# A change to a kernel

A Trainium2 kernel in raw Bass. Each change is traced through the code before it is run; then its result is given, and at the end why.

## The inputs

From the reference program:

~~~python
kernel_name = 'mk_adj_preln_d2_adj_r2_b9e55c'
~~~

The reference program's inputs, by name, type and shape:

~~~text
x: float32 [5120, 64]
adj: float32 [5120, 5120]
L0_gnn_W_u: float32 [64, 64]
L0_gnn_diag_u: float32 [2048]
L0_gnn_par_u: float32 [2]
L0_gnn_W_i: float32 [64, 64]
L0_gnn_diag_i: float32 [3072]
L0_gnn_par_i: float32 [2]
L0_gnn_ln_gamma: float32 [64]
L0_gnn_ln_beta: float32 [64]
L1_gnn_W: float32 [64, 128]
~~~

## The kernel

This version passes the check below. Parts that the changes do not touch are left out, as marked.

~~~python
from contextlib import ExitStack
import concourse.bass as bass
from concourse import mybir
F32 = mybir.dt.float32
ALU = mybir.AluOpType
ACT = mybir.ActivationFunctionType
AX = mybir.AxisListType.X
P = 128
HALF = 64
BLK = 32
EPS = 1e-5
def gnn_kernel(nc, x, adj, w_u, diag_u, par_u, w_i, diag_i, par_i, gamma, beta, w_l1, out):
    N, E = x.shape
    N_USERS = diag_u.shape[0]
    assert E == HALF and w_l1.shape[0] == E
    TILES = N // P
    Q = 4
    GW = Q * P
    GROUPS = N // GW
    CW = 512
    CC = CW // P
    SW = CW // 4
    SUPER = N // (2 * CW)
    TURNS = GROUPS * CC + 1
    BANKS = GROUPS // 2
    CHUNKS = TILES // 8
    CT = 8
    QUARTER = N // 4
    UW = 256
    UNITS = QUARTER // UW
    UC = UW // BLK
    assert CC == Q and UNITS * 2 == GROUPS and CW == 2 * UW and N_USERS % (CT * P) == 0
    with ExitStack() as ctx:
        def sb(name, shape):
            return ctx.enter_context(nc.sbuf_tensor(name, shape, F32))
        def bank(name):
            return ctx.enter_context(nc.psum_tensor(name, [P, 512], F32))
        def sem(name):
            return ctx.enter_context(nc.semaphore(name))
        turned = sb("turned", [P, GROUPS, Q, CW])
        striped = sb("striped", [P, 2, Q, CW])
        unit_in = turned[:, :, :, :].rearrange("p (s a) q c -> p s (a q c)", s=UNITS).rearrange(
            "p s (b c) -> p s b c", c=UW)
        last_in = striped[:, :, :, :].rearrange("p a q c -> p (a q c)").rearrange(
            "p (b c) -> p b c", c=UW)
        unit_t = sb("unit_t", [P, 2, UC, GW])
        turned_t = unit_t[:, 0, :, :].rearrange("p (s c) r -> p s c r", s=2)
        strip_t = unit_t[:, 1, :, :].rearrange("p (s c) r -> p s c r", s=2)
        work = sb("work", [P, 3 * TILES * E])
        cen, sq, h0 = (work[:, i * TILES * E:(i + 1) * TILES * E].rearrange("p (t e) -> p t e", e=E)
                       for i in range(3))
# ... lines 52 to 55 left out
        e_sb = sb("e_sb", [P, TILES, E])
        f_sb = e_sb
        hT = sb("hT", [P, BANKS, GW])
        junk = hT[:, 1:5, :]
        degp = sb("degp", [P, 2 * SUPER, TILES])
        rdeg = sb("rdeg", [P, TILES])
        h0T = unit_t[:, 0, 0, :].rearrange("p (j r) -> p j r", j=Q)
# ... lines 63 to 70 left out
        t_sb = sb("t_sb", [P, CC, 2, E])
# ... lines 72 to 87 left out
        after = 0
        def place(n):
            nonlocal after
            after += n
            assert after <= 2 * TILES * E
            return work[:, after - n:after]
# ... lines 94 to 99 left out
        H = [bank(f"H{b}") for b in range(BANKS)]
        TT = bank("TT")
        TA = [bank("TA0"), bank("TA1")]
# ... lines 103 to 108 left out
        turned_full = [sem(f"turned_full{R}") for R in range(GROUPS)]
# ... lines 110 to 112 left out
        unit_full = [sem(f"unit_full{s}") for s in range(UNITS)]
# ... lines 114 to 137 left out
        res_ready = sem("res_ready")
        blocks_t = sem("blocks_t")
        t_psum = sem("t_psum")
        turn_full = sem("turn_full")
        turned_used = sem("turned_used")
        strip_t_full = sem("strip_t_full")
        strip_used = sem("strip_used")
        shared = sem("shared")
        tT_ready = sem("tT_ready")
        deg_turned = sem("deg_turned")
        deg_striped = sem("deg_striped")
        sum_ready = sem("sum_ready")
# ... lines 150 to 163 left out
        unit_t_full = sem("unit_t_full")
# ... lines 165 to 178 left out
        def both(ap, n):
            return ap.unsqueeze(2).to_broadcast([P, n, E])
        def rows(ap, n):
            return ap.unsqueeze(1).to_broadcast([P, n, E])
        def tiles(k):
            return slice(CT * k, CT * k + CT)
        def strips(eng, g, dst, col, quarter, blocks):
            w = dst.shape[2]
            cols = slice(col + g * quarter, col + g * quarter + w) if isinstance(col, int) \
                else bass.ds(col + g * quarter, w)
            return eng.dma_start(dst[BLK * g:BLK * g + BLK, :, :], a_strip[:, blocks, cols])
        def group_blocks(R):
            n = GW // BLK
            return slice(n * R, n * R + n) if isinstance(R, int) else bass.ds(R * n, n)
        def turn(R, c):
            return R * CC + c + (1 if R or c >= 2 else 0)
        block = ctx.enter_context(nc.Block())
        @block.sync
        def _(sp):
            for k in range(CHUNKS):
                sp.dma_start(xs[:, tiles(k), :], x_v[:, tiles(k), :]).then_inc(x_full[k], 16)
            def load_turned(R, col):
                sp.dma_start(turned[:, R, :, :], a_panel[R][:, :, col]).then_inc(turned_full[R], 16)
            def load_striped(R, col):
                sp.dma_start(striped[:, R % 2, :, :], a_panel[R][:, :, col]).then_inc(striped_full[R % 2], 16)
            order = [2, 10, 10, 10, 10, 10, 10, 10, 10, 10]
            for R in range(GROUPS):
                for r in range(order[R - 1] if R else 0, order[R]):
                    if r < GROUPS:
# ... lines 208 to 239 left out
            for R in range(GROUPS):
                if R < GROUPS - 1:
                    sp.wait_ge(strip_t_full, (SUPER - 1) * GROUPS + R)
                    for g in range(2):
                        strips(sp, g, strip_in[:, (R + 1) % 2, :, :], (2 * SUPER - 1) * CW, SW,
                               group_blocks(R + 1)).then_inc(strip_full[(R + 1) % 2], 16)
                if R == 0:
                    for g in range(2):
                        strips(sp, g, last_in, (UNITS - 1) * UW, QUARTER, group_blocks(GROUPS - 1))\
                            .then_inc(last_full, 16)
                if R % 2:
                    m = R // 2
                    sp.wait_ge(blocks_t, (SUPER - 1) * TILES + Q * (R + 1))
                    for g in range(2):
                        strips(sp, g, unit_in[:, m, :, :], m * UW, QUARTER, group_blocks(0))\
                            .then_inc(unit_full[m], 16)
            def load_units(R, n=UNITS):
                for v in range(n):
                    sp.wait_ge(unit_t_full, R * (2 * UNITS) + (2 * (v + 1) - 2 * UNITS))
                    for g in range(2):
                        strips(sp, g, unit_in[:, v, :, :], v * UW, QUARTER, group_blocks(R))\
                            .then_inc(unit_full[v], 16)
            with sp.Fori(1, GROUPS - 1) as R:
                load_units(R)
            load_units(GROUPS - 1, UNITS - 1)
            for s in range(2):
                sp.wait_ge(stored[s], 16 * (GROUPS // 2))
        @block.gpsimd
        def _(pool):
            pool.memset(ident[:, :], 0.0).then_inc(ident_step, 1)
            pool.memset(zero_w[:, :], 0.0).then_inc(zeros_ready, 1)
            pool.memset(hT[:, 0, :], 0.0).then_inc(zeros_ready, 1)
            pool.memset(center[:, :], 0.0).then_inc(ident_step, 1)
            pool.wait_ge(ident_step, 2)
            pool.affine_select(out=ident[:, :], in_=ident[:, :], compare_op=ALU.not_equal, fill=1.0,
                               base=0, pattern=[[-1, P]], channel_multiplier=1).then_inc(ident_step, 1)
            pool.wait_ge(late_full, 16 * 7)
            for k in range(CHUNKS):
                pool.wait_ge(h0_ready, k + 1)
                pool.tensor_tensor(res[:, tiles(k), :], xs[:, tiles(k), :], h0[:, tiles(k), :], ALU.add)\
                    .then_inc(pool_chain, 1)
                pool.wait_ge(pool_chain, k + 1)
                pool.tensor_tensor(res[:, tiles(k), :], res[:, tiles(k), :], rows(bet[:, :], CT), ALU.add)\
                    .then_inc(res_ready, 1)
            for b in range(3, BANKS):
                pool.wait_ge(cr_ready, 2 * b + 2)
                pool.tensor_tensor(cen[:, tiles(b), :], cen[:, tiles(b), :], res[:, tiles(b), :], ALU.add)\
                    .then_inc(c1_pool, 1)
            pool.wait_ge(x1_mean_ready, 1)
            pool.wait_ge(c1_pool, BANKS - 3)
            for b in range(BANKS):
                pool.tensor_tensor(xs[:, tiles(b), :], cen[:, tiles(b), :], both(x1_mean[:, tiles(b)], CT), ALU.add)\
                    .then_inc(x1_ready, 1)
            pool.wait_ge(x1_ready, CHUNKS)
            pool.wait_ge(f_ready, CHUNKS)
            for u in range(2):
                pool.tensor_copy(stage[:, u, :, :], f_sb[:, Q * u:Q * u + Q, :]).then_inc(stage_ready, 1)
            def store(R, u):
                pool.wait_ge(obuf_ready, R + 1)
                t = slice(Q * R, Q * R + Q) if isinstance(R, int) else bass.ds(R * Q, Q)
                pool.dma_start(out_v[:, t, :], obuf[:, u, :, :]).then_inc(stored[u], 16)
            with pool.Fori(0, GROUPS // 2 - 1) as it:
                for u in range(2):
                    store(it * 2 + u, u)
                    pool.wait_ge(fT_psum, it * 2 + (u + 1))
                    pool.tensor_copy(stage[:, u, :, :], f_sb[:, bass.ds(it * (2 * Q) + (2 + u) * Q, Q), :])\
                        .then_inc(stage_ready, 1)
            for u in range(2):
                store(GROUPS - 2 + u, u)
        @block.tensor
        def _(pe):
# ... lines 311 to 337 left out
            def share_turned(R, q):
                return pe.matmul(TT[0:HALF, :], e_sb[:, Q * R + q, :], turned[:, R, q, :],
                                 start=(R == 0 and q == 0), stop=(R == GROUPS - 1 and q == Q - 1),
                                 skip_group_check=True)
            def share_striped(R, q):
                return pe.matmul(TT[HALF:P, :], e_sb[:, Q * R + q, :], striped[:, R % 2, q, :],
                                 start=(R == 0 and q == 0), stop=(R == GROUPS - 1 and q == Q - 1),
                                 skip_group_check=True)
            def wait_loads(i1, R):
                pe.wait_ge(turned_full[R], i1 * 16)
                pe.wait_ge(striped_full[R % 2], (i1 - 1) * (16 * UNITS) + (16 * (R // 2) + 16))
            def share(i1, R):
                wait_loads(i1, R)
                for q in range(Q):
                    share_turned(R, q)
                    mm = share_striped(R, q)
                mm.then_inc(shared, Q)
            def turn_blocks(i, R, c):
                k = turn(R, c)
                if k >= 2:
                    pe.wait_ge(turn_full, i * TURNS + (k - 1))
                for q in range(Q):
                    mm = pe.transpose(TA[k % 2][:, q * P:(q + 1) * P],
                                      turned[:, R, q, c * P:(c + 1) * P], ident[:, :])
                mm.then_inc(blocks_t, 1)
            def add_turned(R, c):
                a = HALF * (R % 2)
                mm = pe.matmul(H[R // 2][a:a + HALF, :], t_sb[:, c, 0, :], turned_t[:, R % 2, c, :],
                               start=False, stop=False, skip_group_check=True)
                if c == CC - 1:
                    mm.then_inc(turned_used, 1)
            def add_strip(R, c, last):
                a = HALF * (R % 2)
                mm = pe.matmul(H[R // 2][a:a + HALF, :], t_sb[:, c, 1, :], strip_t[:, R % 2, c, :],
                               start=False, stop=last and c == CC - 1, skip_group_check=True)
                if c == CC - 1:
                    mm.then_inc(sum_ready if last and R == GROUPS - 1 else strip_used, 1)
            def superpanel(i, last=False):
                for R in range(GROUPS):
                    turn_blocks(i, R, 0)
                    turn_blocks(i, R, 1)
                    if R == 0:
                        pe.wait_ge(tT_ready, i * 2 + 2)
                        pe.wait_ge(turn_full, i * TURNS + 1)
                        for c in range(CC):
                            mm = pe.transpose(TA[0][:, c * P:(c + 1) * P], tT[:, c * P:(c + 1) * P],
                                              ident[:, :])
                        mm.then_inc(t_psum, 1)
                    else:
                        pe.wait_ge(turn_full, i * TURNS + (turn(R - 1, CC - 1) + 1))
                        if R > 1:
                            pe.wait_ge(strip_t_full, i * GROUPS + (R - 1))
                        for c in range(CC):
                            add_turned(R - 1, c)
                            if R > 1:
                                add_strip(R - 2, c, last)
                    turn_blocks(i, R, 2)
                    turn_blocks(i, R, 3)
                    if R and not last:
                        share(i + 2, R - 1)
                pe.wait_ge(turn_full, i * TURNS + TURNS)
                pe.wait_ge(strip_t_full, i * GROUPS + (GROUPS - 1))
                for c in range(CC):
                    add_turned(GROUPS - 1, c)
                    add_strip(GROUPS - 2, c, last)
                pe.wait_ge(strip_t_full, i * GROUPS + GROUPS)
                if last:
                    for c in range(CC):
                        add_strip(GROUPS - 1, c, last)
                else:
                    wait_loads(i + 2, GROUPS - 1)
                    for c in range(CC):
                        add_strip(GROUPS - 1, c, last)
                        share_turned(GROUPS - 1, c)
                    for q in range(Q):
                        mm = share_striped(GROUPS - 1, q)
                    mm.then_inc(shared, Q)
# ... lines 415 to 453 left out
            def group_out_t(R1, u):
                pe.wait_ge(stage_ready, R1)
                if not (isinstance(R1, int) and R1 == 1):
                    pe.wait_ge(fT_ready, R1 - 1)
                for j in range(2):
                    mm = pe.transpose(TA[0][:, j * P:(j + 1) * P],
                                      stage[:, u, 2 * j:2 * j + 2, :].rearrange("p t e -> p (t e)"),
                                      ident[:, :])
                mm.then_inc(fT_psum, 1)
            def group_out(R1, u):
                pe.wait_ge(fT_ready, R1)
                pe.wait_ge(nT_ready, R1)
                if not (isinstance(R1, int) and R1 == 1):
                    pe.wait_ge(o2_ready, R1 - 1)
                for j in range(2):
                    pe.matmul(TA[1][:, j * P:(j + 1) * P], fT[:, u, j, :], w1T[:, :], start=True, stop=True)
                for q in range(Q):
                    mm = pe.matmul(TA[1][:, (Q + q) * E:(Q + q + 1) * E], nT[:, u, q * P:(q + 1) * P],
                                   w2T[:, :], start=True, stop=True)
                mm.then_inc(out_psum, 1)
            def group_b(R, u, first=False):
                for v in range(UNITS):
                    m = R * UNITS + v
                    if v == 0 and not first:
                        pe.wait_ge(nT_ready, R - 1)
                    for c in range(UC):
                        if c % (UC // 2) == 0:
                            pe.wait_ge(unit_t_full, m * 2 + (1 + c // (UC // 2)))
                        a = HALF * (c % 2)
                        mm = pe.matmul(H[u][a:a + HALF, :], f_cols[:, UC * v + c, :],
                                       unit_t[:, (UNITS * u + v) % 2, c, :], start=(v == 0 and c < 2),
                                       stop=(v == UNITS - 1 and c >= UC - 2), skip_group_check=True)
                    mm.then_inc(unit_used, 1)
                    if v == 1:
                        group_out_t(R + 1, u)
                    if v == 3 and not (isinstance(R, int) and R == 0):
                        group_out(R, 1 - u)
            pe.wait_ge(fcols_dve, 1)
            pe.wait_ge(fcols_act, 1)
            group_b(0, 0, first=True)
            group_b(1, 1, first=True)
# ... lines 495 to 499 left out
        def _(act):
# ... lines 501 to 517 left out
            def degrees(i2, R, q0, n, first=False):
                for q in range(q0, q0 + n):
                    if not first or R:
                        act.wait_ge(deg_striped, Q * R + q - (Q - 1) if first else i2 * (TILES // 2) + (Q * R + q - (Q - 1)))
                    place = degp[:, i2 + 1, Q * R + q:Q * R + q + 1] if isinstance(i2, int) else \
                        degp[:, bass.ds(i2 + 1, 1), Q * R + q:Q * R + q + 1].rearrange("p a b -> p (a b)")
                    act.activation(junk[:, q, :], striped[:, R % 2, q, :], ACT.Copy, accum_out=place)\
                        .then_inc(deg_striped, 1)
            def to_sbuf(i, R, c):
                k = turn(R, c)
                act.wait_ge(blocks_t, i * TILES + (CC * R + c + 1))
                if c == 0 and R >= 2:
                    act.wait_ge(turned_used, i * GROUPS + (R - 1))
                act.copy(turned_t[:, R % 2, c, :], TA[k % 2][:, :]).then_inc(turn_full, 1)
            def superpanel(i, last=False):
                act.wait_ge(shared, i * TILES + TILES)
                act.copy(tT[0:HALF, :], TT[0:HALF, :]).then_inc(tT_ready, 1)
                act.copy(tT[HALF:P, :].rearrange("p (c g k) -> p g c k", g=4, c=CC),
                         TT[HALF:P, :].rearrange("p (g c k) -> p g c k", g=4, c=CC)).then_inc(tT_ready, 1)
                for R in range(GROUPS):
                    to_sbuf(i, R, 0)
                    to_sbuf(i, R, 1)
                    if R == 0:
                        act.wait_ge(t_psum, i + 1)
                        act.copy(t_sb[:, :, :, :], TA[0][:, :].rearrange("p (c w e) -> p c w e", c=CC, w=2))\
                            .then_inc(turn_full, 1)
                    elif not last:
                        act.wait_ge(striped_full[(R - 1) % 2], i * (16 * UNITS) + (16 * UNITS + 16 * ((R - 1) // 2) + 16))
                        degrees(i * 2 + 2, R - 1, 0, 2)
                    to_sbuf(i, R, 2)
                    to_sbuf(i, R, 3)
                    if R and not last:
                        degrees(i * 2 + 2, R - 1, 2, 2)
                    if not (last and R == GROUPS - 1):
                        if R:
                            act.wait_ge(strip_t_full, i * GROUPS + R)
                        for g in range(2, 4):
                            strips(act, g, strip_in[:, (R + 1) % 2, :, :],
                                   i * (2 * CW) + (CW if R < GROUPS - 1 else 3 * CW), SW,
                                   group_blocks((R + 1) % GROUPS)).then_inc(strip_full[(R + 1) % 2], 16)
                    if last and R == 0:
                        act.wait_ge(shared, SUPER * TILES)
                        act.wait_ge(deg_striped, SUPER * TILES)
                        for g in range(2, 4):
                            strips(act, g, last_in, (UNITS - 1) * UW, QUARTER, group_blocks(GROUPS - 1))\
                                .then_inc(last_full, 16)
                    if last and R % 2:
                        act.wait_ge(blocks_t, i * TILES + CC * (R + 1))
                        act.wait_ge(deg_turned, SUPER * TILES)
                        for g in range(2, 4):
                            strips(act, g, unit_in[:, R // 2, :, :], R // 2 * UW, QUARTER, group_blocks(0))\
                                .then_inc(unit_full[R // 2], 16)
                if not last:
                    act.wait_ge(striped_full[(GROUPS - 1) % 2], i * (16 * UNITS) + 2 * 16 * UNITS)
                    degrees(i * 2 + 2, GROUPS - 1, 0, Q)
# ... lines 573 to 596 left out
            act.wait_ge(hvar_ready, 1)
            act.activation(s2[:, :], s1[:, :], ACT.Sqrt).then_inc(hstd_ready, 1)
            for v in range(2):
                act.wait_ge(unit_t_full, 2 * (v + 1))
                for g in range(2, 4):
                    strips(act, g, unit_in[:, v, :, :], v * UW, QUARTER, group_blocks(1)).then_inc(unit_full[v], 16)
            for b in range(BANKS):
                if b < 3:
# ... lines 605 to 613 left out
                    cp = act.copy(f_cols[BLK * g:BLK * g + BLK, :, :].rearrange("p (a q) e -> p a q e", q=4)[:, :, q, :],
                                  f_sb[BLK * q:BLK * q + BLK, 10 * g:10 * g + 10, :])
            cp.then_inc(fcols_act, 1)
            def group_b(R, u, loads=UNITS, first=False):
                for v in range(UNITS):
                    if (2 if isinstance(R, int) and R == 0 else 0) <= v < loads:
                        act.wait_ge(unit_t_full, R * (2 * UNITS) + 2 * (v + 1))
                        for g in range(2, 4):
                            strips(act, g, unit_in[:, v, :, :], v * UW, QUARTER, group_blocks(R + 1))\
                                .then_inc(unit_full[v], 16)
                    if v == 2:
                        act.wait_ge(fT_psum, R + 1)
                        if not first:
                            act.wait_ge(out_psum, R - 1)
                        act.copy(fT[:, u, :, :], TA[0][:, 0:2 * P].rearrange("p (j r) -> p j r", j=2))\
                            .then_inc(fT_ready, 1)
                act.wait_ge(unit_used, R * UNITS + UNITS)
                act.copy(nT[:, u, :], H[u][:, :]).then_inc(nT_ready, 1)
            group_b(0, 0, first=True)
            group_b(1, 1, first=True)
            with act.Fori(1, GROUPS // 2 - 1) as it:
                group_b(it * 2, 0)
                group_b(it * 2 + 1, 1)
            group_b(GROUPS - 2, 0, loads=UNITS - 1)
            group_b(GROUPS - 1, 1, loads=0)
        @block.vector
        def _(dve):
            chain = [0]
            def link(ins):
                chain[0] += 1
                ins.then_inc(dve_chain, 1)
                dve.wait_ge(dve_chain, chain[0])
            def inverse(t):
                link(dve.reciprocal(rs[:, t], s2[:, t]))
                link(dve.tensor_tensor(sn[:, t], rs[:, t], rs[:, t], ALU.mult))
                link(dve.tensor_tensor(sn[:, t], sn[:, t], s1[:, t], ALU.mult))
                link(dve.tensor_scalar(sn[:, t], sn[:, t], -0.5, 1.5, ALU.mult, ALU.add))
                link(dve.tensor_tensor(rs[:, t], rs[:, t], sn[:, t], ALU.mult))
# ... lines 652 to 655 left out
                dve.memset(w[0:E, E:P], 0.0)
                link(dve.memset(w[E:P, 0:E], 0.0))
            link(dve.tensor_tensor(center[:, :], center[:, :], ident[:, :], ALU.add))
            for k in range(CHUNKS):
                dve.wait_ge(x_full[k], 16)
                dve.tensor_reduce(s1[:, tiles(k)], xs[:, tiles(k), :], AX, ALU.add).then_inc(dve_chain, 1)
            chain[0] += CHUNKS
            dve.wait_ge(dve_chain, chain[0])
# ... lines 664 to 676 left out
            for k in range(CHUNKS):
                dve.scalar_tensor_tensor(h0[:, tiles(k), :], cen[:, tiles(k), :], 0.0, both(rs[:, tiles(k)], CT),
                                         ALU.max, ALU.mult).then_inc(h0_ready, 1)
                if k == 0:
# ... lines 681 to 683 left out
                    NU = N_USERS // P
                    link(dve.tensor_scalar(scale[:, 0:NU], TA[0][:, 0:NU], parp[:, 0:1], None, ALU.mult))
                    dve.tensor_scalar(scale[:, NU:TILES], TA[0][:, NU:TILES], parp[:, 1:2], None, ALU.mult)\
                        .then_inc(consts_ready, 1)
            dve.wait_ge(consts_ready, 1)
            for k in range(CHUNKS):
                dve.wait_ge(hw_psum, k + 1)
                link(dve.tensor_tensor(e_sb[:, tiles(k), :], TA[1][:, :].rearrange("p (t e) -> p t e", t=CT),
                                       both(scale[:, tiles(k)], CT), ALU.mult))
                dve.tensor_tensor(e_sb[:, tiles(k), :], e_sb[:, tiles(k), :], h0[:, tiles(k), :], ALU.add)\
                    .then_inc(e_ready, 1)
            def degrees(i2, i1, R):
                dve.wait_ge(turned_full[R], i1 * 16)
                place = degp[:, i2, Q * R:Q * R + Q] if isinstance(i2, int) else \
                    degp[:, bass.ds(i2, 1), Q * R:Q * R + Q].rearrange("p j q -> p (j q)")
                dve.tensor_reduce(place, turned[:, R, :, :], AX, ALU.add).then_inc(deg_turned, Q)
            def superpanel(i, last=False):
                for R in range(GROUPS):
                    dve.wait_ge(strip_full[R % 2], i * (64 * UNITS) + (64 * (R // 2) + 64))
                    if R >= 2:
                        dve.wait_ge(strip_used, i * GROUPS + (R - 1))
                    elif R == 0:
                        dve.wait_ge(shared, i * TILES + TILES)
                    dve.transpose(strip_t[:, R % 2, :, :].rearrange("p c (b k) -> p b c k", k=BLK),
                                  strip_in[:, R % 2, :, :].rearrange("p b (c k) -> p b c k", k=BLK))\
                        .then_inc(strip_t_full, 1)
                    if R and not last:
                        degrees(i * 2 + 2, i + 2, R - 1)
                if not last:
                    degrees(i * 2 + 2, i + 2, GROUPS - 1)
            for R in range(GROUPS // 2):
                degrees(0, 1, R)
            dve.wait_ge(late_full, 16 * 7)
            link(dve.memset(gam_center[:, P:P + 2], 0.0))
            link(dve.tensor_scalar(gam_center[:, 0:P], center[:, :], gam[:, 0:1], None, ALU.mult))
# ... lines 719 to 732 left out
            link(dve.tensor_copy(w2T[0:E, :], TA[0][0:E, 64:128]))
            link(dve.tensor_copy(w2T[E:P, :], TA[0][E:P, 0:64]))
            dve.tensor_copy(turn_center[:, :], TA[1][:, 0:P + 2]).then_inc(late_ready, 1)
            for R in range(GROUPS // 2, GROUPS):
                degrees(0, 1, R)
            with dve.Fori(0, SUPER - 1) as i:
                superpanel(i)
            superpanel(SUPER - 1, last=True)
            def transpose_half(src, k, half):
                c = slice(half * (UC // 2), (half + 1) * (UC // 2))
                cols = slice(half * (UW // 2), (half + 1) * (UW // 2))
                dve.transpose(unit_t[:, k, c, :].rearrange("p c (b k) -> p b c k", k=BLK),
                              src[:, :, cols].rearrange("p b (c k) -> p b c k", k=BLK)).then_inc(unit_t_full, 1)
            def transpose_unit(src, k):
                for half in range(2):
                    transpose_half(src, k, half)
            dve.wait_ge(deg_turned, SUPER * TILES)
            dve.wait_ge(deg_striped, SUPER * TILES)
            link(dve.tensor_reduce(rdeg[:, :], degp[:, :, :].rearrange("p j c -> p c j"), AX, ALU.add))
            link(dve.tensor_scalar(rdeg[:, :], rdeg[:, :], 1.0, None, ALU.add))
            link(dve.reciprocal(rdeg[:, :], rdeg[:, :]))
            dve.wait_ge(unit_full[0], 64)
            dve.wait_ge(turned_used, SUPER * GROUPS - 1)
            transpose_half(unit_in[:, 0, :, :], 0, 0)
            dve.wait_ge(turned_used, SUPER * GROUPS)
            transpose_half(unit_in[:, 0, :, :], 0, 1)
            dve.wait_ge(unit_full[1], 64)
            dve.wait_ge(strip_used, SUPER * GROUPS - 1)
            transpose_half(unit_in[:, 1, :, :], 1, 0)
            dve.wait_ge(sum_ready, 1)
            transpose_half(unit_in[:, 1, :, :], 1, 1)
            for b in range(BANKS):
                dve.wait_ge(hsq_ready, b + 1)
                dve.tensor_reduce(s1[:, tiles(b)], sq[:, tiles(b), :], AX, ALU.add).then_inc(dve_chain, 1)
            chain[0] += BANKS
            dve.wait_ge(dve_chain, chain[0])
# ... lines 769 to 806 left out
            def group_out(R1, R_half, u, first=False):
                cols = TA[1][:, :].rearrange("p (w q e) -> p w q e", q=Q, w=2)
                dve.wait_ge(out_psum, R1)
                if not (isinstance(R1, int) and R1 == 1):
                    dve.wait_ge(obuf_ready, R1 - 1)
                t = slice(Q * R1 - Q, Q * R1) if isinstance(R1, int) else bass.ds(R1 * Q - Q, Q)
                dve.tensor_tensor(o1[:, :, :], cols[:, 1, :, :], both(rdeg[:, t], Q), ALU.mult)\
                    .then_inc(o1_ready, 1)
                dve.tensor_tensor(o2[:, :, :], cols[:, 0, :, :], xs[:, t, :], ALU.add).then_inc(o2_ready, 1)
                dve.wait_ge(o1_ready, R1)
                dve.wait_ge(o2_ready, R1)
                if not first:
                    dve.wait_ge(stored[u], R_half * 16)
                dve.tensor_tensor(obuf[:, u, :, :], o1[:, :, :], o2[:, :, :], ALU.add).then_inc(obuf_ready, 1)
            def units_ahead(R, u, loads, n=UNITS):
                for w in range(2, 2 + n):
                    if n < UNITS and w == UNITS - 1:
                        dve.wait_ge(last_full, 64)
                    else:
                        dve.wait_ge(unit_full[w % UNITS], loads + w // UNITS * 64)
                    dve.wait_ge(unit_used, R * UNITS + (w - 1))
                    src = last_in if n < UNITS and w == UNITS - 1 else unit_in[:, w % UNITS, :, :]
                    transpose_unit(src, (UNITS * u + w) % 2)
            units_ahead(0, 0, 64)
            units_ahead(1, 1, 128)
            group_out(1, 0, 0, first=True)
            units_ahead(2, 0, 192)
            group_out(2, 0, 1, first=True)
            with dve.Fori(1, GROUPS // 2 - 1) as it:
                units_ahead(it * 2 + 1, 1, it * 128 + 128)
                group_out(it * 2 + 1, it, 0)
                units_ahead(it * 2 + 2, 0, it * 128 + 192)
                group_out(it * 2 + 2, it, 1)
            units_ahead(GROUPS - 1, 1, 64 * GROUPS, n=UNITS - 2)
            group_out(GROUPS - 1, GROUPS // 2 - 1, 0)
            group_out(GROUPS, GROUPS // 2 - 1, 1)
_INS = ['x', 'adj', 'L0_gnn_W_u', 'L0_gnn_diag_u', 'L0_gnn_par_u', 'L0_gnn_W_i', 'L0_gnn_diag_i',
        'L0_gnn_par_i', 'L0_gnn_ln_gamma', 'L0_gnn_ln_beta', 'L1_gnn_W']
_OUTS = [((5120, 64), 'float32')]
def kernel(**inputs):
# ... lines 847 to 852 left out
    for name in _INS:
        a = _np.ascontiguousarray(inputs[name])
        arrays[f"in_{name}_dram"] = a
        args.append(nc.dram_tensor(f"in_{name}_dram", a.shape, _mybir.dt.from_np(a.dtype), kind="ExternalInput").ap())
    for i, (shape, dtype) in enumerate(_OUTS):
        dt = _mybir.dt.from_np(_np.dtype(dtype))
        args.append(nc.dram_tensor(f"out_{i}_dram", shape, dt, kind="ExternalOutput").ap())
# ... lines 860 to 864 left out
~~~

## The check

Each version is built for the chip and then run in the instruction-level simulator with its race detector on. The run must end, and the outputs must be finite and agree with the reference within bounds. A version can fail by a data race, a semaphore race, a deadlock, NaN or inf, wrong values, a read of memory that it has not written, or a refusal by the build. The simulator fills memory that was never written with NaN and refuses most reads of bytes that still belong to an earlier tile. The race detector takes semaphore waits and drains, with what follows from them, as order. Queue order serves between TensorE's matmuls and transposes, except in the row-tile case below; on another engine it does not order a compute instruction's write after an earlier compute instruction's read, whatever the distance. It also counts as data races, when nothing orders them, two engines on one PSUM bank and 32-partition quadrant, reads included; two matmuls from different row tiles of one tiling mode into one bank and quadrant; and two Pool instructions in which different Q7 cores both read or both write the same 16 partitions, the cores being counted from each operand's start partition. A wait on an engine's compute instruction covers its earlier compute instructions. Most reads of SBUF or PSUM bytes last written under another tensor's name are refused, padding included.

## Change 1, to the kernel above

~~~diff
--- before.py
+++ after.py
@@ -56,6 +56,9 @@
         e_sb = sb("e_sb", [P, TILES, E])
         f_sb = e_sb
         hT = sb("hT", [P, BANKS, GW])
+        last_turned = h0.rearrange("p t e -> p (t e)")[:, 0:CC * GW].rearrange("p (c r) -> p c r", c=CC)
+        last_strips = [hT[:, 0:CC, :],
+                       e_sb[:, :, :].rearrange("p t e -> p (t e)")[:, 0:CC * GW].rearrange("p (c r) -> p c r", c=CC)]
         junk = hT[:, 1:5, :]
         degp = sb("degp", [P, 2 * SUPER, TILES])
         rdeg = sb("rdeg", [P, TILES])
@@ -190,6 +193,10 @@
         def group_blocks(R):
             n = GW // BLK
             return slice(n * R, n * R + n) if isinstance(R, int) else bass.ds(R * n, n)
+        def turned_place(R, last):
+            return last_turned if last and R == GROUPS - 1 else turned_t[:, R % 2]
+        def strip_place(R, last):
+            return last_strips[R - GROUPS + 2] if last and R >= GROUPS - 2 else strip_t[:, R % 2]
         def turn(R, c):
             return R * CC + c + (1 if R or c >= 2 else 0)
         block = ctx.enter_context(nc.Block())
@@ -201,7 +208,7 @@
                 sp.dma_start(turned[:, R, :, :], a_panel[R][:, :, col]).then_inc(turned_full[R], 16)
             def load_striped(R, col):
                 sp.dma_start(striped[:, R % 2, :, :], a_panel[R][:, :, col]).then_inc(striped_full[R % 2], 16)
-            order = [2, 10, 10, 10, 10, 10, 10, 10, 10, 10]
+            order = [1, 2, 6, 7, 8, 9, 10, 10, 10, 10]
             for R in range(GROUPS):
                 for r in range(order[R - 1] if R else 0, order[R]):
                     if r < GROUPS:
@@ -245,7 +252,7 @@
                                group_blocks(R + 1)).then_inc(strip_full[(R + 1) % 2], 16)
                 if R == 0:
                     for g in range(2):
-                        strips(sp, g, last_in, (UNITS - 1) * UW, QUARTER, group_blocks(GROUPS - 1))\
+                        strips(sp, g, last_in, 0, QUARTER, group_blocks(GROUPS - 1))\
                             .then_inc(last_full, 16)
                 if R % 2:
                     m = R // 2
@@ -253,15 +260,16 @@
                     for g in range(2):
                         strips(sp, g, unit_in[:, m, :, :], m * UW, QUARTER, group_blocks(0))\
                             .then_inc(unit_full[m], 16)
-            def load_units(R, n=UNITS):
-                for v in range(n):
+            def load_units(R, units=range(UNITS)):
+                for v in units:
                     sp.wait_ge(unit_t_full, R * (2 * UNITS) + (2 * (v + 1) - 2 * UNITS))
                     for g in range(2):
                         strips(sp, g, unit_in[:, v, :, :], v * UW, QUARTER, group_blocks(R))\
                             .then_inc(unit_full[v], 16)
+            sp.wait_ge(unit_t_full, 3)
             with sp.Fori(1, GROUPS - 1) as R:
                 load_units(R)
-            load_units(GROUPS - 1, UNITS - 1)
+            load_units(GROUPS - 1, range(1, UNITS))
             for s in range(2):
                 sp.wait_ge(stored[s], 16 * (GROUPS // 2))
         @block.gpsimd
@@ -360,15 +368,15 @@
                     mm = pe.transpose(TA[k % 2][:, q * P:(q + 1) * P],
                                       turned[:, R, q, c * P:(c + 1) * P], ident[:, :])
                 mm.then_inc(blocks_t, 1)
-            def add_turned(R, c):
+            def add_turned(R, c, last):
                 a = HALF * (R % 2)
-                mm = pe.matmul(H[R // 2][a:a + HALF, :], t_sb[:, c, 0, :], turned_t[:, R % 2, c, :],
+                mm = pe.matmul(H[R // 2][a:a + HALF, :], t_sb[:, c, 0, :], turned_place(R, last)[:, c, :],
                                start=False, stop=False, skip_group_check=True)
                 if c == CC - 1:
                     mm.then_inc(turned_used, 1)
             def add_strip(R, c, last):
                 a = HALF * (R % 2)
-                mm = pe.matmul(H[R // 2][a:a + HALF, :], t_sb[:, c, 1, :], strip_t[:, R % 2, c, :],
+                mm = pe.matmul(H[R // 2][a:a + HALF, :], t_sb[:, c, 1, :], strip_place(R, last)[:, c, :],
                                start=False, stop=last and c == CC - 1, skip_group_check=True)
                 if c == CC - 1:
                     mm.then_inc(sum_ready if last and R == GROUPS - 1 else strip_used, 1)
@@ -388,7 +396,7 @@
                         if R > 1:
                             pe.wait_ge(strip_t_full, i * GROUPS + (R - 1))
                         for c in range(CC):
-                            add_turned(R - 1, c)
+                            add_turned(R - 1, c, last)
                             if R > 1:
                                 add_strip(R - 2, c, last)
                     turn_blocks(i, R, 2)
@@ -398,7 +406,7 @@
                 pe.wait_ge(turn_full, i * TURNS + TURNS)
                 pe.wait_ge(strip_t_full, i * GROUPS + (GROUPS - 1))
                 for c in range(CC):
-                    add_turned(GROUPS - 1, c)
+                    add_turned(GROUPS - 1, c, last)
                     add_strip(GROUPS - 2, c, last)
                 pe.wait_ge(strip_t_full, i * GROUPS + GROUPS)
                 if last:
@@ -488,6 +496,7 @@
                         group_out_t(R + 1, u)
                     if v == 3 and not (isinstance(R, int) and R == 0):
                         group_out(R, 1 - u)
+            pe.wait_ge(unit_t_full, 3)
             pe.wait_ge(fcols_dve, 1)
             pe.wait_ge(fcols_act, 1)
             group_b(0, 0, first=True)
@@ -523,20 +532,22 @@
                         degp[:, bass.ds(i2 + 1, 1), Q * R + q:Q * R + q + 1].rearrange("p a b -> p (a b)")
                     act.activation(junk[:, q, :], striped[:, R % 2, q, :], ACT.Copy, accum_out=place)\
                         .then_inc(deg_striped, 1)
-            def to_sbuf(i, R, c):
+            def to_sbuf(i, R, c, last=False):
                 k = turn(R, c)
                 act.wait_ge(blocks_t, i * TILES + (CC * R + c + 1))
-                if c == 0 and R >= 2:
+                if c == 0 and last and R == GROUPS - 1:
+                    act.wait_ge(res_ready, CHUNKS)
+                elif c == 0 and R >= 2:
                     act.wait_ge(turned_used, i * GROUPS + (R - 1))
-                act.copy(turned_t[:, R % 2, c, :], TA[k % 2][:, :]).then_inc(turn_full, 1)
+                act.copy(turned_place(R, last)[:, c, :], TA[k % 2][:, :]).then_inc(turn_full, 1)
             def superpanel(i, last=False):
                 act.wait_ge(shared, i * TILES + TILES)
                 act.copy(tT[0:HALF, :], TT[0:HALF, :]).then_inc(tT_ready, 1)
                 act.copy(tT[HALF:P, :].rearrange("p (c g k) -> p g c k", g=4, c=CC),
                          TT[HALF:P, :].rearrange("p (g c k) -> p g c k", g=4, c=CC)).then_inc(tT_ready, 1)
                 for R in range(GROUPS):
-                    to_sbuf(i, R, 0)
-                    to_sbuf(i, R, 1)
+                    to_sbuf(i, R, 0, last)
+                    to_sbuf(i, R, 1, last)
                     if R == 0:
                         act.wait_ge(t_psum, i + 1)
                         act.copy(t_sb[:, :, :, :], TA[0][:, :].rearrange("p (c w e) -> p c w e", c=CC, w=2))\
@@ -544,8 +555,8 @@
                     elif not last:
                         act.wait_ge(striped_full[(R - 1) % 2], i * (16 * UNITS) + (16 * UNITS + 16 * ((R - 1) // 2) + 16))
                         degrees(i * 2 + 2, R - 1, 0, 2)
-                    to_sbuf(i, R, 2)
-                    to_sbuf(i, R, 3)
+                    to_sbuf(i, R, 2, last)
+                    to_sbuf(i, R, 3, last)
                     if R and not last:
                         degrees(i * 2 + 2, R - 1, 2, 2)
                     if not (last and R == GROUPS - 1):
@@ -559,7 +570,7 @@
                         act.wait_ge(shared, SUPER * TILES)
                         act.wait_ge(deg_striped, SUPER * TILES)
                         for g in range(2, 4):
-                            strips(act, g, last_in, (UNITS - 1) * UW, QUARTER, group_blocks(GROUPS - 1))\
+                            strips(act, g, last_in, 0, QUARTER, group_blocks(GROUPS - 1))\
                                 .then_inc(last_full, 16)
                     if last and R % 2:
                         act.wait_ge(blocks_t, i * TILES + CC * (R + 1))
@@ -597,7 +608,7 @@
             act.wait_ge(hvar_ready, 1)
             act.activation(s2[:, :], s1[:, :], ACT.Sqrt).then_inc(hstd_ready, 1)
             for v in range(2):
-                act.wait_ge(unit_t_full, 2 * (v + 1))
+                act.wait_ge(unit_t_full, 3 + v)
                 for g in range(2, 4):
                     strips(act, g, unit_in[:, v, :, :], v * UW, QUARTER, group_blocks(1)).then_inc(unit_full[v], 16)
             for b in range(BANKS):
@@ -614,9 +625,9 @@
                     cp = act.copy(f_cols[BLK * g:BLK * g + BLK, :, :].rearrange("p (a q) e -> p a q e", q=4)[:, :, q, :],
                                   f_sb[BLK * q:BLK * q + BLK, 10 * g:10 * g + 10, :])
             cp.then_inc(fcols_act, 1)
-            def group_b(R, u, loads=UNITS, first=False):
+            def group_b(R, u, loads=range(UNITS), first=False):
                 for v in range(UNITS):
-                    if (2 if isinstance(R, int) and R == 0 else 0) <= v < loads:
+                    if v in loads:
                         act.wait_ge(unit_t_full, R * (2 * UNITS) + 2 * (v + 1))
                         for g in range(2, 4):
                             strips(act, g, unit_in[:, v, :, :], v * UW, QUARTER, group_blocks(R + 1))\
@@ -629,13 +640,13 @@
                             .then_inc(fT_ready, 1)
                 act.wait_ge(unit_used, R * UNITS + UNITS)
                 act.copy(nT[:, u, :], H[u][:, :]).then_inc(nT_ready, 1)
-            group_b(0, 0, first=True)
+            group_b(0, 0, loads=range(2, UNITS), first=True)
             group_b(1, 1, first=True)
             with act.Fori(1, GROUPS // 2 - 1) as it:
                 group_b(it * 2, 0)
                 group_b(it * 2 + 1, 1)
-            group_b(GROUPS - 2, 0, loads=UNITS - 1)
-            group_b(GROUPS - 1, 1, loads=0)
+            group_b(GROUPS - 2, 0, loads=range(1, UNITS))
+            group_b(GROUPS - 1, 1, loads=range(0))
         @block.vector
         def _(dve):
             chain = [0]
@@ -656,6 +667,11 @@
                 dve.memset(w[0:E, E:P], 0.0)
                 link(dve.memset(w[E:P, 0:E], 0.0))
             link(dve.tensor_tensor(center[:, :], center[:, :], ident[:, :], ALU.add))
+            def degrees(i2, i1, R):
+                dve.wait_ge(turned_full[R], i1 * 16)
+                place = degp[:, i2, Q * R:Q * R + Q] if isinstance(i2, int) else \
+                    degp[:, bass.ds(i2, 1), Q * R:Q * R + Q].rearrange("p j q -> p (j q)")
+                dve.tensor_reduce(place, turned[:, R, :, :], AX, ALU.add).then_inc(deg_turned, Q)
             for k in range(CHUNKS):
                 dve.wait_ge(x_full[k], 16)
                 dve.tensor_reduce(s1[:, tiles(k)], xs[:, tiles(k), :], AX, ALU.add).then_inc(dve_chain, 1)
@@ -687,32 +703,49 @@
                         .then_inc(consts_ready, 1)
             dve.wait_ge(consts_ready, 1)
             for k in range(CHUNKS):
+                if k >= 2:
+                    degrees(0, 1, 2 * k - 4)
+                    degrees(0, 1, 2 * k - 3)
                 dve.wait_ge(hw_psum, k + 1)
                 link(dve.tensor_tensor(e_sb[:, tiles(k), :], TA[1][:, :].rearrange("p (t e) -> p t e", t=CT),
                                        both(scale[:, tiles(k)], CT), ALU.mult))
                 dve.tensor_tensor(e_sb[:, tiles(k), :], e_sb[:, tiles(k), :], h0[:, tiles(k), :], ALU.add)\
                     .then_inc(e_ready, 1)
-            def degrees(i2, i1, R):
-                dve.wait_ge(turned_full[R], i1 * 16)
-                place = degp[:, i2, Q * R:Q * R + Q] if isinstance(i2, int) else \
-                    degp[:, bass.ds(i2, 1), Q * R:Q * R + Q].rearrange("p j q -> p (j q)")
-                dve.tensor_reduce(place, turned[:, R, :, :], AX, ALU.add).then_inc(deg_turned, Q)
+            def transpose_half(src, k, half):
+                c = slice(half * (UC // 2), (half + 1) * (UC // 2))
+                cols = slice(half * (UW // 2), (half + 1) * (UW // 2))
+                dve.transpose(unit_t[:, k, c, :].rearrange("p c (b k) -> p b c k", k=BLK),
+                              src[:, :, cols].rearrange("p b (c k) -> p b c k", k=BLK)).then_inc(unit_t_full, 1)
+            def transpose_unit(src, k):
+                for half in range(2):
+                    transpose_half(src, k, half)
             def superpanel(i, last=False):
                 for R in range(GROUPS):
                     dve.wait_ge(strip_full[R % 2], i * (64 * UNITS) + (64 * (R // 2) + 64))
-                    if R >= 2:
+                    if R >= 2 and not (last and R >= GROUPS - 2):
                         dve.wait_ge(strip_used, i * GROUPS + (R - 1))
                     elif R == 0:
                         dve.wait_ge(shared, i * TILES + TILES)
-                    dve.transpose(strip_t[:, R % 2, :, :].rearrange("p c (b k) -> p b c k", k=BLK),
+                    dve.transpose(strip_place(R, last).rearrange("p c (b k) -> p b c k", k=BLK),
                                   strip_in[:, R % 2, :, :].rearrange("p b (c k) -> p b c k", k=BLK))\
                         .then_inc(strip_t_full, 1)
                     if R and not last:
                         degrees(i * 2 + 2, i + 2, R - 1)
+                    if last and R == 1:
+                        dve.wait_ge(deg_turned, SUPER * TILES)
+                        dve.wait_ge(deg_striped, SUPER * TILES)
+                        link(dve.tensor_reduce(rdeg[:, :], degp[:, :, :].rearrange("p j c -> p c j"), AX, ALU.add))
+                        link(dve.tensor_scalar(rdeg[:, :], rdeg[:, :], 1.0, None, ALU.add))
+                        link(dve.reciprocal(rdeg[:, :], rdeg[:, :]))
+                    if last and R == GROUPS - 2:
+                        dve.wait_ge(unit_full[0], 64)
+                        dve.wait_ge(turned_used, SUPER * GROUPS - 2)
+                        transpose_half(unit_in[:, 0, :, :], 0, 1)
+                        dve.wait_ge(unit_full[1], 64)
+                        dve.wait_ge(strip_used, SUPER * GROUPS - 3)
+                        transpose_half(unit_in[:, 1, :, :], 1, 0)
                 if not last:
                     degrees(i * 2 + 2, i + 2, GROUPS - 1)
-            for R in range(GROUPS // 2):
-                degrees(0, 1, R)
             dve.wait_ge(late_full, 16 * 7)
             link(dve.memset(gam_center[:, P:P + 2], 0.0))
             link(dve.tensor_scalar(gam_center[:, 0:P], center[:, :], gam[:, 0:1], None, ALU.mult))
@@ -733,33 +766,14 @@
             link(dve.tensor_copy(w2T[0:E, :], TA[0][0:E, 64:128]))
             link(dve.tensor_copy(w2T[E:P, :], TA[0][E:P, 0:64]))
             dve.tensor_copy(turn_center[:, :], TA[1][:, 0:P + 2]).then_inc(late_ready, 1)
-            for R in range(GROUPS // 2, GROUPS):
+            for R in range(2 * CHUNKS - 4, GROUPS):
                 degrees(0, 1, R)
             with dve.Fori(0, SUPER - 1) as i:
                 superpanel(i)
             superpanel(SUPER - 1, last=True)
-            def transpose_half(src, k, half):
-                c = slice(half * (UC // 2), (half + 1) * (UC // 2))
-                cols = slice(half * (UW // 2), (half + 1) * (UW // 2))
-                dve.transpose(unit_t[:, k, c, :].rearrange("p c (b k) -> p b c k", k=BLK),
-                              src[:, :, cols].rearrange("p b (c k) -> p b c k", k=BLK)).then_inc(unit_t_full, 1)
-            def transpose_unit(src, k):
-                for half in range(2):
-                    transpose_half(src, k, half)
-            dve.wait_ge(deg_turned, SUPER * TILES)
-            dve.wait_ge(deg_striped, SUPER * TILES)
-            link(dve.tensor_reduce(rdeg[:, :], degp[:, :, :].rearrange("p j c -> p c j"), AX, ALU.add))
-            link(dve.tensor_scalar(rdeg[:, :], rdeg[:, :], 1.0, None, ALU.add))
-            link(dve.reciprocal(rdeg[:, :], rdeg[:, :]))
-            dve.wait_ge(unit_full[0], 64)
             dve.wait_ge(turned_used, SUPER * GROUPS - 1)
             transpose_half(unit_in[:, 0, :, :], 0, 0)
-            dve.wait_ge(turned_used, SUPER * GROUPS)
-            transpose_half(unit_in[:, 0, :, :], 0, 1)
-            dve.wait_ge(unit_full[1], 64)
-            dve.wait_ge(strip_used, SUPER * GROUPS - 1)
-            transpose_half(unit_in[:, 1, :, :], 1, 0)
-            dve.wait_ge(sum_ready, 1)
+            dve.wait_ge(strip_used, SUPER * GROUPS - 2)
             transpose_half(unit_in[:, 1, :, :], 1, 1)
             for b in range(BANKS):
                 dve.wait_ge(hsq_ready, b + 1)
@@ -820,25 +834,26 @@
                 dve.tensor_tensor(obuf[:, u, :, :], o1[:, :, :], o2[:, :, :], ALU.add).then_inc(obuf_ready, 1)
             def units_ahead(R, u, loads, n=UNITS):
                 for w in range(2, 2 + n):
-                    if n < UNITS and w == UNITS - 1:
+                    resident = isinstance(R, int) and R * UNITS + w == (GROUPS - 1) * UNITS
+                    if resident:
                         dve.wait_ge(last_full, 64)
                     else:
                         dve.wait_ge(unit_full[w % UNITS], loads + w // UNITS * 64)
                     dve.wait_ge(unit_used, R * UNITS + (w - 1))
-                    src = last_in if n < UNITS and w == UNITS - 1 else unit_in[:, w % UNITS, :, :]
-                    transpose_unit(src, (UNITS * u + w) % 2)
+                    transpose_unit(last_in if resident else unit_in[:, w % UNITS, :, :], (UNITS * u + w) % 2)
             units_ahead(0, 0, 64)
             units_ahead(1, 1, 128)
             group_out(1, 0, 0, first=True)
             units_ahead(2, 0, 192)
             group_out(2, 0, 1, first=True)
-            with dve.Fori(1, GROUPS // 2 - 1) as it:
+            with dve.Fori(1, GROUPS // 2 - 2) as it:
                 units_ahead(it * 2 + 1, 1, it * 128 + 128)
                 group_out(it * 2 + 1, it, 0)
                 units_ahead(it * 2 + 2, 0, it * 128 + 192)
                 group_out(it * 2 + 2, it, 1)
-            units_ahead(GROUPS - 1, 1, 64 * GROUPS, n=UNITS - 2)
-            group_out(GROUPS - 1, GROUPS // 2 - 1, 0)
+            for R in range(GROUPS - 3, GROUPS):
+                units_ahead(R, R % 2, 64 * (R + 1), n=UNITS if R < GROUPS - 1 else UNITS - 2)
+                group_out(R, (R - 1) // 2, (R - 1) % 2)
             group_out(GROUPS, GROUPS // 2 - 1, 1)
 _INS = ['x', 'adj', 'L0_gnn_W_u', 'L0_gnn_diag_u', 'L0_gnn_par_u', 'L0_gnn_W_i', 'L0_gnn_diag_i',
         'L0_gnn_par_i', 'L0_gnn_ln_gamma', 'L0_gnn_ln_beta', 'L1_gnn_W']
~~~

### Trace

1. Hunks in order.
- New aliases `last_turned` (in `h0`, `work`), `last_strips` (`hT[:, 0:4]`, `e_sb`); helpers `turned_place`, `strip_place`.
- SP `order` of first loads (`turned_full`, `striped_full`).
- SP and ACT: `last_in` loads column 0; `load_units` takes a range; SP `wait_ge(unit_t_full, 3)`.
- PE `add_turned`/`add_strip` read the new places; PE `wait_ge(unit_t_full, 3)`.
- ACT `to_sbuf` writes `turned_place`, waits `res_ready`; early unit loads wait `3 + v`; `group_b` load ranges.
- DVE: `degrees` moved into the `e_sb` loop; `rdeg` moved to R=1 of the last superpanel; two half transposes moved to R=8; new tail waits; `resident` unit; `Fori` shortened.

2. Numbers: N=5120, TILES=40, GROUPS=10, SUPER=5, BANKS=5, CHUNKS=5, UNITS=5, UC=8, TURNS=41. CC*GW=2048 fits in TILES*E=2560, so the aliases are in bounds and no space is added. `turned_t` slot s is `unit_t[:,0,4s:4s+4]`; `strip_t` slot s is `unit_t[:,1,4s:4s+4]`. `unit_in[:,m]` covers `turned` groups 2m, 2m+1.

3. `last_turned`. ACT writes it at i=4, R=9 after `res_ready>=5`, which covers Pool's reads of `h0`. DVE's `h0` reads end at `e_ready`, precede DVE's later `strip_t_full` increments, and ACT waits on `strip_t_full` at R=8. PE reads after `turn_full >= 205`. The dropped `turned_used` wait guarded slot 1, which R=9 no longer writes. Later reuse of `work` is left out.

4. `last_strips`. DVE writes `hT[:,0:4]` at R=8 with no `strip_used` wait. Earlier accessors in the printed lines are ACT's `junk` writes and Pool's memset. The new `deg_striped >= 200` wait at R=1 orders the `junk` writes. `e_sb` at R=9: PE's reads in `share` are closed by `dve.wait_ge(shared, 200)` at R=0. PE reads both after `strip_t_full` 49 and 50. The later ACT writes of `hT` are left out.

5. `deg_turned`/`deg_striped` at 200 in the last superpanel. All `degrees` calls sit in i≤3, so both counts are reached without a cycle. Initial degrees: k=2,3,4 give R=0..5, then `range(6,10)`; ten calls, total 40 as before. The `x` DMAs are issued before any adjacency load; the rest of the SP opening is left out. `order` still reaches 10.

6. Half transposes at R=8, i=4. `transpose_half(unit_in0, 0, 1)` writes `turned_t` slot 1, last read by `add_turned(7)`, which makes `turned_used` 40+8=48 = SUPER*GROUPS-2. Slot 1 is not rewritten by ACT at R=9. `transpose_half(unit_in1, 1, 0)` writes `strip_t` slot 0, last read by `add_strip(6)`. Earlier superpanels give 10 `strip_used` each, so 40+7=47 = SUPER*GROUPS-3. PE issues both in its R=8 step, needing `strip_t_full>=47` (DVE R=6) and `turn_full` of R=7; no cycle. `unit_full[0]>=64` needs SP and ACT loads at R=1, `unit_full[1]` at R=3. ACT's R=3 needs only `strip_t_full` 43. Both are reachable.

7. Tail. `(0,0)` writes `turned_t` slot 0 after `turned_used>=49` (`add_turned(8)`). `(1,1)` writes `strip_t` slot 1 after `strip_used>=48` (`add_strip(7)`). Both counts match the last readers.

8. New meaning of `unit_t_full`: 1=(unit0,half1), 2=(unit1,half0), 3=(unit0,half0), 4=(unit1,half1). PE, unit 0, needs 1 and 3: the added wait 3 covers it. Unit 1 waits 3 then 4, covering half0 (2) and half1 (4). SP at R=1, v=0 waits 2 in `load_units`, too low alone, but the added `sp.wait_ge(unit_t_full, 3)` closes it; v=1 waits 4. ACT waits 3 and 4. All increments come from DVE in order, so each count is unambiguous.

9. `unit_full[0]` semaphore race? The second load is issued after `unit_t_full>=3`, which follows DVE's wait at 64. For `unit_full[1]`, reload follows count 4, after its wait. Closed.

10. Unit stream. Global unit n = 5R+w. `units_ahead(R, ..., loads=64(R+1))`: w=2..4 wait 64(R+1) for group R, w=5,6 wait 64(R+2) for group R+1. The `Fori` now runs it=1,2: R=3,4,5,6, with `group_out` 3..6. The Python loop gives R=7,8,9 with loads 512, 576, 640, matching `it*128+128` at it=3 (512), `it*128+192` (576). `group_out(7,3,0)`, `(8,3,1)`, `(9,4,0)` match the old calls; then `(10,4,1)`. `u=R%2` matches.

11. Resident unit: 5R+w=45 holds at R=8, w=5 (int R). R=9 has w=2..4, n=47..49; R=7 reaches 41. It is unit v=0 of group 9, and `last_in` is loaded at column 0, group 9, by both SP and ACT; `last_full` totals 64. Group 9 loads: SP `range(1,5)`, ACT `group_b(8, loads=range(1,5))`. Waits: R=8, w=6: `unit_full[1]>=640`, ten loads of 64, met. R=9, w=2,3,4: 640 on `unit_full[2..4]`; unit 4 is now loaded ten times. `unit_full[0]` ends at 576, last waited at R=7, w=5: 512+64=576. All are met. SP waits for R=9: 80+2(v+1), equal to ACT's 8*10+2(v+1).

12. ACT `group_b(0)` loads `range(2,5)`, equal to the old condition; `v in loads` is plain Python. `last_in` loads on SP at R=0 keep their old guards.

13. DVE neighbours. After the linked `rdeg` chain comes the R=2 transpose on other buffers. `rdeg` writes at an earlier time: does it share bytes with a live `work` region? It is its own `sb`. `degrees` inserted in the `e_sb` loop writes `degp` only. Dynamic-index writes of `degp` are covered by the waits at 200. At R=8 the transpose into `hT` reads `strip_in` slot 0; the SP and ACT reload waits on `strip_t_full` are unchanged.

14. Removed waits: `turned_used>=50`, `strip_used>=49` and `sum_ready>=1` on DVE. DVE's later work starts with `hsq_ready`, whose producer is left out; its printed successors write `s1`, `unit_t` slots under `unit_used`, and `o1`, `o2` and `obuf` in `group_out`. `units_ahead(0)`, w=2 waits `unit_used>=1`, which comes from PE after all of the superpanel. `strip_used` ends at 49, with `add_strip(8)` now reading `hT`. The evacuation of H into `hT`, the writes of `cen`/`sq`/`res`/`f_sb` and the PE preamble are left out, so their order against PE's reads of `hT`, `e_sb` and `h0` cannot be shown. PE's three reads all precede or carry `sum_ready`, and ACT's `junk` already used `hT`. Whether `res` shares bytes with `h0` (lines 52 to 55) is left out too; if it did, `last_turned` would overwrite it.

15. Names: each alias is a view of one tensor, written and read under that name; PE operands are SBUF fp32 starting at partition 0, like the old ones, and DVE transpose destinations have the same [P,4,512] shape.

16. Weighing. No fault is found in the printed lines: counts, slots and the reordered `unit_t_full` all agree. The riskiest new access is `transpose_half(unit_in[:, 0, :, :], 0, 1)` over `turned_t` slot 1, closed by `dve.wait_ge(turned_used, SUPER * GROUPS - 2)`, followed by the `hT` write, closed by `deg_striped>=200`. The residual risk lies in the unseen lines around `order` and the reuse of `work` and `hT`, most likely as a data race. The forecast is a pass.

Verdict before the run: it passes the check (chance of passing: 66 in 100).

### Result

The version passed the check.

## Why change 1 passed

A near version failed with a data race:

~~~text
RaceCondition: Single-core race (core 0)
WRITE(turned) without proper synchronization with prior op READ(turned) which is DVE instruction #175, but this WRITE is only synchronized with DVE instructions through #173. The current op is SDMA packets on HWDGE queue of SP (qSPDynamicHW) engines 0,1,2,3,4,5,6,7,8,9,10,11,12,13,14,15 (#217 on engine 0).
Prior Instruction I-3737 : DVE StreamTranspose wait:S[turned_used]>=49 out=[dt.float32@unit_t_set:[[8192, 128], [32, 16], [512, 4], [1, 32]]] in=[dt.float32@turned_set:[[20480, 128], [256, 16], [1, 128]]]  update:S[unit_t_full]++1
[cut]
~~~

From that version to this one:

~~~diff
--- before.py
+++ after.py
@@ -267,4 +267,5 @@
                         strips(sp, g, unit_in[:, v, :, :], v * UW, QUARTER, group_blocks(R))\
                             .then_inc(unit_full[v], 16)
+            sp.wait_ge(unit_t_full, 3)
             with sp.Fori(1, GROUPS - 1) as R:
                 load_units(R)
@@ -496,4 +497,5 @@
                     if v == 3 and not (isinstance(R, int) and R == 0):
                         group_out(R, 1 - u)
+            pe.wait_ge(unit_t_full, 3)
             pe.wait_ge(fcols_dve, 1)
             pe.wait_ge(fcols_act, 1)
@@ -607,5 +609,5 @@
             act.activation(s2[:, :], s1[:, :], ACT.Sqrt).then_inc(hstd_ready, 1)
             for v in range(2):
-                act.wait_ge(unit_t_full, 2 * (v + 1))
+                act.wait_ge(unit_t_full, 3 + v)
                 for g in range(2, 4):
                     strips(act, g, unit_in[:, v, :, :], v * UW, QUARTER, group_blocks(1)).then_inc(unit_full[v], 16)
~~~

The weakest place is the meaning of `unit_t_full`. DVE's first four half transposes now run as (unit 0, half 1), (unit 1, half 0), (unit 0, half 0), (unit 1, half 1). Unit 0 is therefore fully read at count 3, not 2.

`load_units` at R=1, v=0 still waits 10+2-10=2. In the original kernel that was enough, because both halves of unit 0 came first.

The rule comes from the check and the message: a DMA write must be ordered, by semaphore waits or drains and what follows from them, after a compute instruction's earlier read of the same bytes.

The near version lacked `sp.wait_ge(unit_t_full, 3)`. Its SP write into `turned` (aliased by `unit_in`) was synchronized only through DVE #173. The read was #175, I-3737, which waits `turned_used>=49` and so is `transpose_half(unit_in[:, 0, :, :], 0, 0)`, the third increment. The added wait covers it.

`act.wait_ge(unit_t_full, 3 + v)` closes the same hazard for ACT's reload of unit 0, where the old value was 2. `pe.wait_ge(unit_t_full, 3)` keeps PE from reading half 0 of `unit_t[:, 0]` at count 1, before DVE writes it. Neither wait was removed alone in a run, and the nearby waits on `hvar_ready` and `fcols_dve`, whose producers are left out, may already give that order.

On a chip. No chip run of this version is shown, and a pass in the simulator leaves that open.

The trace in hindsight. Step 8 decided it: it renumbered `unit_t_full`, found SP's wait of 2 too low and named the added wait at 3.

Step 6 is false in "ACT's R=3 needs only `strip_t_full` 43". It also waits `turned_used>=42`, `blocks_t>=176` and `deg_turned>=200`; all are reachable, so the conclusion stands.

Step 14 is false in listing the writes of `res` as left out: Pool's two writes of `res` are printed, and so is its later add into `cen`.

Step 16 ranked the transpose into `turned_t` slot 1 as riskiest; the near run broke at SP's reload of `unit_in[:, 0]`.

Steps 3, 4, 5 and 14 rested partly on left-out lines. The pass settles those doubts (`order`, reuse of `work` and `hT`, `res` against `h0`) for the simulator only.

To carry over. When producers that increment one counting semaphore are reordered, write down what each count now means. Then recheck every waiter, including unchanged formulas in loaders that overwrite the source and in matmuls that read the result.
